# A change to a kernel

A Trainium2 kernel in Tile for eight cores. Each change is traced through the code before it is run; then its result is given, and at the end why.

## The inputs

From the reference program:

~~~python
kernel_name = 'mk_xattn_ffn_d2_seqx_r8_6b52ad'
~~~

The reference program's inputs, by name, type and shape, before any split over the cores:

~~~text
x: bfloat16 [8, 128, 512]
ctx_4096: bfloat16 [8, 128, 512]
L0_xattn_Wt: bfloat16 [128, 128]
L0_xattn_Wp: bfloat16 [128, 128]
L0_xattn_Wg: bfloat16 [128, 128]
L0_xattn_Wz: bfloat16 [128, 16]
L0_xattn_gn_w: bfloat16 [128]
L0_xattn_gn_b: bfloat16 [128]
L0_ffn_weight_q: bfloat16 [512, 512]
L0_ffn_fp8_scales: bfloat16 [2048]
L0_ffn_bias: bfloat16 [512]
L1_xattn_Wq: bfloat16 [1536, 512]
L1_xattn_Wk: bfloat16 [384, 512]
L1_xattn_Wv: bfloat16 [384, 512]
L1_xattn_Wo: bfloat16 [512, 1536]
L1_ffn_kernel: bfloat16 [512, 512]
L1_ffn_bias: bfloat16 [512]
~~~

## The kernel

This version passes the check below.

~~~python
import math
from contextlib import ExitStack
import concourse.bass as bass
import concourse.tile as tile
from concourse import mybir
BF = mybir.dt.bfloat16
F16 = mybir.dt.float16
F32 = mybir.dt.float32
ALU = mybir.AluOpType
ACT = mybir.ActivationFunctionType
AX = mybir.AxisListType
ET = mybir.EngineType
MAGIC = 12582912.0
HB = 1536.0
def input_shard_spec():
    m = ("core_a", "core_b", "hbm")
    return {
        "x": (m, None, None),
        "ctx_4096": (m, None, None),
        "L1_xattn_Wq": (m, None),
        "L1_xattn_Wo": (m, None),
        "L1_ffn_kernel": (None, m),
    }
def kernel(tc, ins, outs):
    nc = tc.nc
    V, A, G, T, S = nc.vector, nc.scalar, nc.gpsimd, nc.tensor, nc.sync
    out = outs[0]
    es = ExitStack()
    with (
        tc.sbuf_pool(name="w", bufs=1) as wp,
        tc.sbuf_pool(name="wk", bufs=2) as sp,
        tc.psum_pool(name="pt", bufs=3) as ptp,
        tc.psum_pool(name="pm", bufs=2) as pmp,
        tc.psum_pool(name="pw", bufs=1) as pwp,
        tc.psum_pool(name="ps", bufs=2) as psp,
        tc.manual_schedule(engines={ET.PE, ET.DVE, ET.Activation, ET.Pool, ET.SP}),
    ):
        def sb(shape, dt, name):
            return wp.tile(shape, dt, name=name)
        def col(name, n=1):
            return wp.tile([128, n], F32, name=name)
        cs = sb([128, 512], BF, "cs")
        xs = sb([128, 512], BF, "xs")
        w0 = {n: sb([128, 128], BF, "n" + n) for n in ("Wp", "Wg", "Wt")}
        wz = sb([128, 16], BF, "wz")
        gnw = sb([128, 1], BF, "gnw")
        gnb = sb([128, 1], BF, "gnb")
        wqn = sb([128, 4, 512], BF, "wqn")
        fsc = sb([128, 4, 4], BF, "fsc")
        b0 = sb([128, 512], BF, "b0")
        b1 = sb([128, 512], BF, "b1")
        wkn = sb([128, 3, 512], BF, "wkn")
        wvn = sb([128, 3, 512], BF, "wvn")
        wqs = sb([96, 2, 512], BF, "wqs")
        wos = sb([64, 1536], BF, "wos")
        kns = sb([128, 4, 64], BF, "kns")
        wqt = sb([128, 4, 2, 96], BF, "wqt")
        wot = sb([128, 12 * 64 + 12], BF, "wot")
        kdt = sb([128, 4, 64], BF, "kdt")
        wqT = sb([128, 8, 4 * 2 * 96], BF, "wqT")
        woT = sb([128, 8, 12 * 64 + 12], BF, "woT")
        kd = sb([128, 8, 4 * 64], BF, "kd")
        evs = [sb([128, 8, 256], BF, f"every{i}") for i in range(2)]
        cc = es.enter_context(tc.collective(replica_groups=[list(range(8))],
                                            shared_outs=[wqT[:], woT[:], kd[:], evs[0][:], evs[1][:]], sems=5))
        S.dma_start(out=cs[:], in_=ins["ctx_4096"][0])
        A.dma_start(out=w0["Wg"][:], in_=ins["L0_xattn_Wg"][:, :])
        S.dma_start(out=xs[:], in_=ins["x"][0])
        A.dma_start(out=wz[:], in_=ins["L0_xattn_Wz"][:, :])
        S.dma_start(out=wqs[:], in_=ins["L1_xattn_Wq"][:, :].rearrange("(b p) k -> p b k", p=96))
        S.dma_start(out=w0["Wp"][:], in_=ins["L0_xattn_Wp"][:, :])
        A.dma_start(out=w0["Wt"][:], in_=ins["L0_xattn_Wt"][:, :])
        A.dma_start(out=fsc[:], in_=ins["L0_ffn_fp8_scales"][:].rearrange("(b p k) -> p b k", p=128, k=4))
        A.dma_start(out=gnw[:], in_=ins["L0_xattn_gn_w"][:].rearrange("(p o) -> p o", o=1))
        nc.scalar.preload_act_table_set("natural_log_exp_and_others")
        S.dma_start(out=wqn[:], in_=ins["L0_ffn_weight_q"][:, :].rearrange("(b p) k -> p b k", p=128))
        S.dma_start(out=wos[:], in_=ins["L1_xattn_Wo"][:, :])
        S.dma_start(out=wkn[:], in_=ins["L1_xattn_Wk"][:, :].rearrange("(b p) k -> p b k", p=128))
        S.dma_start(out=wvn[:], in_=ins["L1_xattn_Wv"][:, :].rearrange("(b p) k -> p b k", p=128))
        wzb = sb([128, 8, 16], BF, "wzb")
        idf = sb([128, 128], F32, "idf")
        gm = sb([128, 8, 16], F32, "gm")
        idb = sb([128, 128], BF, "idb")
        idh = sb([128, 128], F16, "idh")
        wrm = sb([128, 512], BF, "wrm")
        o512 = sb([128, 1], BF, "o512")
        eps = col("eps")
        hb = col("hb")
        vv = sb([128, 2, 4, 97], BF, "vv")
        V.memset(wrm[:], 1.0)
        V.memset(eps[:], 1e-5)
        V.memset(o512[:], 1.0 / 512.0)
        V.memset(hb[:], MAGIC)
        V.memset(vv[:, :, :, 96:97], 1.0)
        G.memset(idf[:], 0.0)
        G.affine_select(out=idf[:], in_=idf[:], compare_op=ALU.not_equal, fill=1.0, base=0,
                        pattern=[[-1, 128]], channel_multiplier=1)
        G.memset(gm[:], 1.0 / 16.0)
        G.affine_select(out=gm[:], in_=gm[:], compare_op=ALU.is_ge, fill=0.0, base=0,
                        pattern=[[-16, 8], [0, 16]], channel_multiplier=1)
        G.affine_select(out=gm[:], in_=gm[:], compare_op=ALU.is_ge, fill=0.0, base=15,
                        pattern=[[16, 8], [0, 16]], channel_multiplier=-1)
        G.tensor_tensor(wzb[:], gm[:], wz[:].unsqueeze(1).to_broadcast([128, 8, 16]), ALU.mult)
        G.dma_start(out=gnb[:], in_=ins["L0_xattn_gn_b"][:].rearrange("(p o) -> p o", o=1))
        G.dma_start(out=kns[:], in_=ins["L1_ffn_kernel"][:, :].rearrange("(b p) f -> p b f", p=128))
        G.dma_start(out=b0[:], in_=ins["L0_ffn_bias"][:].rearrange("(o n) -> o n", o=1).to_broadcast([128, 512]))
        G.dma_start(out=b1[:], in_=ins["L1_ffn_bias"][:].rearrange("(o n) -> o n", o=1).to_broadcast([128, 512]))
        V.tensor_copy(idb[:], idf[:])
        V.tensor_copy(idh[:], idf[:])
        gmf = gm[:].rearrange("p a b -> p (a b)")
        def flat(t):
            return t[:].rearrange("p a b -> p (a b)")
        dm = pwp.tile([128, 512], F32, name="pw")
        def warm(n, t=None):
            for _ in range(n):
                T.matmul((t or dm)[:], lhsT=wrm[:, :128], rhs=wrm[:], start=True, stop=True)
        def tr(srcs, dt=BF):
            p = ptp.tile([128, 1024], dt, name="ptp")
            for i, s in enumerate(srcs):
                T.transpose(p[:, i * 128:(i + 1) * 128], s, (idb if dt is BF else idh)[:])
            return p
        nsc = -1.0 / math.sqrt(96.0)
        def bcast(dst, src, j):
            return cc.remote_dma_broadcast_einops(dst[:], src, remote_sem=cc.sems[j], repeat="R p f -> S p R f")
        junk = sb([128, 512], BF, "junk")
        sc_j = sb([128, 512], BF, "scj")
        warm(4)
        cst = col("cst", 6)
        cmv = col("cmv", 2)
        st = col("xst", 6)
        mv = col("xmv", 2)
        csc = sb([128, 512], BF, "csc")
        cmb = sb([128, 1], BF, "cmb")
        wgT = sb([128, 128], BF, "wgT")
        wzT = sb([128, 128], BF, "wzT")
        uT = sb([128, 128], BF, "uT")
        wpT = sb([128, 128], BF, "wpT")
        gsb = sb([128, 512], F32, "gsb")
        xh = sb([128, 512], BF, "xh")
        lx = col("lx")
        rx = col("rx")
        p = tr([w0["Wg"][:]])
        V.bn_stats(cst[:], cs[:])
        V.bn_aggr(cmv[:], cst[:])
        V.tensor_copy(wgT[:], p[:, :128])
        V.bn_stats(st[:], xs[:])
        V.tensor_scalar(csc[:], cs[:], cmv[:, 0:1], None, ALU.subtract)
        V.bn_aggr(mv[:], st[:])
        V.tensor_copy(cmb[:], cmv[:, 0:1])
        A.activation(lx[:], mv[:, 1:2], ACT.Ln, bias=eps[:])
        A.activation(rx[:], lx[:], ACT.Exp, scale=-0.5)
        pgg = pmp.tile([128, 512], F32, name="pm")
        T.matmul(pgg[:], lhsT=wgT[:], rhs=cs[:], start=True, stop=True)
        pz_ = tr([flat(wzb)])
        V.tensor_copy(wzT[:], pz_[:, :128])
        p = tr([w0["Wp"][:]])
        V.tensor_copy(wpT[:], p[:, :128])
        pz = psp.tile([128, 128], F32, name="ps")
        T.matmul(pz[:], lhsT=w0["Wt"][:], rhs=wzT[:], start=True, stop=True)
        A.copy(uT[:], pz[:])
        V.tensor_scalar(xh[:], xs[:], mv[:, 0:1], rx[:], ALU.subtract, ALU.mult)
        A.copy(gsb[:], pgg[:])
        pwq = ptp.tile([128, 4, 2, 96], BF, name="ptp")
        def q_tr(d):
            for b in range(2):
                T.transpose(pwq[:, d, b, :], wqs[:, b, d * 128:(d + 1) * 128], idb[:96, :96])
        q_tr(0)
        q_tr(1)
        pu = psp.tile([128, 512], F32, name="ps")
        T.matmul(pu[:], lhsT=uT[:], rhs=csc[:], start=True, stop=True)
        pp = pmp.tile([128, 512], F32, name="pm")
        T.matmul(pp[:], lhsT=wpT[:], rhs=xh[:], start=True, stop=True)
        pub = pmp.tile([128, 1], F32, name="pm")
        T.matmul(pub[:], lhsT=uT[:], rhs=cmb[:], start=True, stop=True)
        umv = col("umv", 4)
        A.activation(sc_j[:], pu[:], ACT.Square, accum_out=umv[:, 2:3])
        arow = col("arow")
        V.scalar_tensor_tensor(junk[:], pp[:], 1.0, gsb[:], ALU.mult, ALU.mult, accum_out=arow[:])
        V.tensor_copy(umv[:, 0:1], pub[:])
        V.tensor_scalar(umv[:, 3:4], umv[:, 0:1], umv[:, 0:1], None, ALU.mult)
        V.scalar_tensor_tensor(umv[:, 1:2], umv[:, 2:3], 1.0 / 512, umv[:, 3:4], ALU.mult, ALU.add)
        wd = sb([128, 4, 4, 128], BF, "wd")
        fs32 = col("fs32", 4)
        V.tensor_copy(fs32[:], fsc[:, 2, :])
        def wd_block(b, eng, k0=0, k1=4):
            eng.tensor_tensor(wd[:, b, k0:k1], wqn[:, b, k0 * 128:k1 * 128].rearrange("p (k c) -> p k c", k=k1 - k0),
                              fsc[:, b, k0:k1].unsqueeze(2).to_broadcast([128, k1 - k0, 128]), ALU.mult)
        wd_block(0, G)
        wd_block(1, G)
        for k in range(3):
            A.activation(wd[:, 2, k, :], wqn[:, 2, k * 128:(k + 1) * 128], ACT.Copy, scale=fs32[:, k:k + 1])
        q_tr(2)
        q_tr(3)
        warm(1)
        cT = sb([128, 4, 128], BF, "cT")
        pa_ = pmp.tile([128, 1], F32, name="pm")
        T.matmul(pa_[:], lhsT=gmf, rhs=arow[:], start=True, stop=True)
        pg = psp.tile([128, 2], F32, name="ps")
        T.matmul(pg[:], lhsT=gmf, rhs=umv[:, 0:2], start=True, stop=True)
        pc = tr([cs[:, i * 128:(i + 1) * 128] for i in range(4)])
        warm(1)
        gs = col("gs", 4)
        at = col("at", 6)
        wd_block(3, V)
        A.activation(at[:, 0:1], pa_[:], ACT.Square, scale=256.0)
        A.activation(gs[:, 2:3], pg[:, 0:1], ACT.Square)
        V.tensor_scalar(gs[:, 3:4], pg[:, 1:2], gs[:, 2:3], 0.0, ALU.subtract, ALU.max)
        A.activation(at[:, 1:2], at[:, 0:1], ACT.Ln, scale=gs[:, 3:4], bias=eps[:])
        A.activation(at[:, 2:3], at[:, 1:2], ACT.Exp, scale=-0.5)
        wd_block(2, V, 3, 4)
        al = col("al")
        base = sb([128, 512], F32, "base")
        V.scalar_tensor_tensor(base[:], xs[:], mv[:, 0:1], csc[:], ALU.subtract, ALU.add)
        gnw32 = col("gnw32")
        V.tensor_scalar(gnw32[:], gnw[:], 256.0, None, ALU.mult)
        V.scalar_tensor_tensor(al[:], pa_[:], at[:, 2:3], gnw32[:], ALU.mult, ALU.mult)
        x1b = sb([128, 512], BF, "x1b")
        V.scalar_tensor_tensor(x1b[:], pu[:], al[:], base[:], ALU.mult, ALU.add)
        base2 = sb([128, 512], F32, "base2")
        G.tensor_tensor(base2[:], base[:], b0[:], ALU.add)
        A.activation(wqt[:].rearrange("p a b c -> p (a b c)"), pwq[:].rearrange("p a b c -> p (a b c)"), ACT.Copy, scale=nsc)
        inc_q = bcast(wqT, wqt[:].rearrange("p a b c -> p (a b c)"), 0)
        A.copy(flat(cT), pc[:, :512])
        wkT = sb([128, 4, 384], BF, "wkT")
        wvT = sb([128, 4, 384], BF, "wvT")
        kT = sb([96, 4, 256], BF, "kT")
        kvs = [(dst, src[:, b, d * 128:(d + 1) * 128]) for dst, src in ((wkT, wkn), (wvT, wvn))
               for d in range(4) for b in range(3)]
        def kv_tr(j):
            return tr([s for _, s in kvs[j * 8:j * 8 + 8]])
        def kv_ev(j, p):
            if j == 0:
                A.copy(flat(wkT)[:, 0:1024], p[:])
            elif j == 1:
                V.tensor_copy(flat(wkT)[:, 1024:1536], p[:, :512])
                A.copy(flat(wvT)[:, 0:512], p[:, 512:])
            else:
                A.copy(flat(wvT)[:, 512:1536], p[:])
        def k_mm(xT, j, hs, eng=None):
            pk = pmp.tile([96, 4, 128], F32, name="pm") if j else psp.tile([96, 4, 128], F32, name="ps")
            for i, h in enumerate(hs):
                for d in range(4):
                    T.matmul(pk[:, i, :], lhsT=wkT[:, d, h * 96:(h + 1) * 96], rhs=xT[:, d, :],
                             start=d == 0, stop=d == 3)
            (V.tensor_copy if eng is V else A.copy)(kT[:, hs[0]:hs[-1] + 1, j * 128:(j + 1) * 128], pk[:, :len(hs), :])
        pvs = []
        def vv_ev(eng=V):
            pv, j = pvs.pop()
            (A.copy if eng is A else V.tensor_copy)(vv[:, j, :, 0:96], pv[:])
        def vv_mm(xT, j, eng, ev=True):
            pv = pmp.tile([128, 4, 96], F32, name="pm") if j else psp.tile([128, 4, 96], F32, name="ps")
            for d in range(4):
                T.matmul(pv[:].rearrange("p a b -> p (a b)"), lhsT=xT[:, d, :], rhs=wvT[:, d, :], start=d == 0, stop=d == 3)
            pvs.append((pv, j))
            if ev:
                vv_ev(eng)
        wdT = sb([128, 4, 512], BF, "wdT")
        pwd = [ptp.tile([128, 2, 4, 128], BF, name="ptp") for _ in range(2)]
        for bs_ in ((0, 2, 3), (1,)):
            for k2 in range(2):
                for b in bs_:
                    for k in range(2):
                        T.transpose(pwd[k2][:, k, b, :], wd[:, b, k2 * 2 + k, :], idb[:])
        A.copy(wdT[:, 0:2, :].rearrange("p a b -> p (a b)"), pwd[0][:].rearrange("p a b c -> p (a b c)"))
        V.tensor_copy(wdT[:, 2:4, :].rearrange("p a b -> p (a b)"), pwd[1][:].rearrange("p a b c -> p (a b c)"))
        V.tensor_copy(gs[:, 0:1], pg[:, 0:1])
        p = tr([x1b[:, i * 128:(i + 1) * 128] for i in range(4)])
        x1T = sb([128, 4, 128], BF, "x1T")
        V.tensor_copy(flat(x1T), p[:, :512])
        p0 = kv_tr(0)
        py = psp.tile([128, 512], F32, name="ps")
        for k in range(4):
            T.matmul(py[:], lhsT=x1T[:, k, :], rhs=wdT[:, k, :], start=k == 0, stop=k == 3)
        ssq = col("ssq", 3)
        A.activation(sc_j[:], x1b[:], ACT.Square, accum_out=ssq[:, 0:1])
        A.activation(ssq[:, 1:2], ssq[:, 0:1], ACT.Ln, scale=1.0 / 512, bias=eps[:])
        r1 = col("r1")
        A.activation(r1[:], ssq[:, 1:2], ACT.Exp, scale=-0.5)
        x1p = sb([128, 512], F32, "x1p")
        V.scalar_tensor_tensor(x1p[:], pu[:], al[:], base2[:], ALU.mult, ALU.add)
        U16 = mybir.dt.uint16
        kab = sb([128, 4, 64], BF, "kab")
        km = sb([128, 3, 64], BF, "km")
        am = wp.tile([64, 3], F32, name="am")
        kt = sb([128, 4, 64], F32, "kt")
        kR = sb([128, 2, 64], F32, "kR")
        def kq_a0():
            V.tensor_scalar(kab[:].bitcast(U16), kns[:].bitcast(U16), 0x7FFF, None, ALU.bitwise_and)
            V.tensor_tensor(km[:, 0:2, :], kab[:, 0:2, :], kab[:, 2:4, :], ALU.max)
            V.tensor_tensor(km[:, 2, :], km[:, 0, :], km[:, 1, :], ALU.max)
        def kq_a1():
            pk_ = ptp.tile([64, 128], BF, name="ptp")
            T.transpose(pk_[:], km[:, 2, :], idb[:])
            V.tensor_reduce(am[:, 0:1], pk_[:], axis=AX.X, op=ALU.max)
            V.tensor_scalar(am[:, 1:2], am[:, 0:1], 1e-30, 1.0 / 127.0, ALU.max, ALU.mult)
            V.reciprocal(am[:, 2:3], am[:, 1:2])
        def kq_b():
            pR = pmp.tile([128, 2, 64], F32, name="pm")
            for j in range(2):
                T.matmul(pR[:, j, :], lhsT=am[:, 1 + j:2 + j].to_broadcast([64, 128]), rhs=idf[:64, :64], start=True, stop=True)
            A.copy(kR[:], pR[:])
            G.tensor_tensor(kt[:], kns[:], kR[:, 1, :].unsqueeze(1).to_broadcast([128, 4, 64]), ALU.mult)
            G.tensor_scalar(kt[:], kt[:], MAGIC, -MAGIC, ALU.add, ALU.add)
            G.tensor_tensor(kdt[:], kt[:], kR[:, 0, :].unsqueeze(1).to_broadcast([128, 4, 64]), ALU.mult)
        kv_ev(0, p0)
        kq_a0()
        p1 = kv_tr(1)
        A.copy(flat(wkT)[:, 1024:1536], p1[:, :512])
        p2 = kv_tr(2)
        x2 = sb([128, 512], F32, "x2")
        bmv = col("bmv", 6)
        V.scalar_tensor_tensor(x2[:], py[:], r1[:], x1p[:], ALU.mult, ALU.add, accum_out=bmv[:, 2:3])
        V.tensor_scalar(bmv[:, 3:4], bmv[:, 2:3], bmv[:, 2:3], -1.0 / (512.0 * 512.0), ALU.mult, ALU.mult)
        V.tensor_scalar(bmv[:, 0:1], bmv[:, 2:3], 1.0 / 512, None, ALU.mult)
        V.tensor_scalar(bmv[:, 4:5], bmv[:, 3:4], eps[:], None, ALU.add)
        A.activation(sc_j[:], x2[:], ACT.Square, accum_out=bmv[:, 5:6])
        l2 = col("l2")
        r2 = col("r2")
        A.activation(l2[:], bmv[:, 5:6], ACT.Ln, scale=1.0 / 512, bias=bmv[:, 4:5])
        A.activation(r2[:], l2[:], ACT.Exp, scale=-0.5)
        V.tensor_copy(flat(wvT)[:, 0:512], p1[:, 512:])
        kq_a1()
        k_mm(cT, 0, [0, 1, 2, 3])
        V.tensor_copy(flat(wvT)[:, 512:1536], p2[:])
        x2n = sb([128, 512], BF, "x2n")
        xT2 = sb([128, 4, 128], BF, "xT2")
        pxs = []
        for j in range(2):
            h = slice(256 * j, 256 * j + 256)
            V.tensor_scalar(x2n[:, h], x2[:, h], bmv[:, 0:1], r2[:], ALU.subtract, ALU.mult)
            pxs.append(tr([x2n[:, i * 128:(i + 1) * 128] for i in range(2 * j, 2 * j + 2)]))
        for j in range(2):
            (A.copy if j else V.tensor_copy)(flat(xT2)[:, 256 * j:256 * j + 256], pxs[j][:, :256])
        vv_mm(cT, 0, A)
        cc.wait_inc(cc.sems[0], inc_q, acquire=[wqT[:]])
        R = col("R", 4)
        G.tensor_tensor(R[:, 0:1], umv[:, 0:1], gs[:, 0:1], ALU.subtract)
        G.tensor_tensor(R[:, 0:1], R[:, 0:1], al[:], ALU.mult)
        G.tensor_tensor(R[:, 1:2], mv[:, 0:1], gnb[:], ALU.add)
        G.tensor_tensor(R[:, 1:2], R[:, 1:2], cmv[:, 0:1], ALU.add)
        G.tensor_tensor(R[:, 2:3], R[:, 1:2], R[:, 0:1], ALU.add)
        qT = sb([96, 16, 128], BF, "qT")
        osb = sb([128, 16, 96], BF, "osb")
        of = flat(osb)
        oT = sb([128, 12, 128], BF, "oT")
        mn = col("mn", 16)
        rs = col("rs", 16)
        def q_half(g, u, eng):
            pq = ptp.tile([96, 2, 128], F32, name="ptp")
            for i in range(2):
                h = g * 4 + u * 2 + i
                for d in range(4):
                    o = (d * 2 + h % 2) * 96
                    T.matmul(pq[:, i, :], lhsT=wqT[:, h // 2, o:o + 96], rhs=xT2[:, d, :], start=d == 0, stop=d == 3)
            (V.tensor_copy if eng is V else A.copy)(qT[:, g * 4 + u * 2:g * 4 + u * 2 + 2, :], pq[:])
        def q_mm(g, eng=None):
            pq = pmp.tile([96, 4, 128], F32, name="pm")
            for i in range(4):
                h = g * 4 + i
                for d in range(4):
                    o = (d * 2 + h % 2) * 96
                    T.matmul(pq[:, i, :], lhsT=wqT[:, h // 2, o:o + 96], rhs=xT2[:, d, :], start=d == 0, stop=d == 3)
            (V.tensor_copy if eng is V else A.copy)(qT[:, g * 4:g * 4 + 4, :], pq[:])
        Ps, PTs = {}, {}
        def s_half(g, u):
            if u == 0:
                Ps[g] = sp.tile([128, 4, 256], BF, name="P")
            ps = psp.tile([128, 2, 256], F32, name="ps")
            for i in range(2):
                T.matmul(ps[:, i, :], lhsT=qT[:, g * 4 + u * 2 + i, :], rhs=kT[:, g, :], start=True, stop=True)
            h0 = g * 4 + u * 2
            V.tensor_reduce(mn[:, h0:h0 + 2], ps[:], axis=AX.X, op=ALU.min)
            for i in range(2):
                A.activation(Ps[g][:, u * 2 + i, :], ps[:, i, :], ACT.Exp, bias=mn[:, h0 + i:h0 + i + 1], scale=-1.0)
        def s_mm(g):
            s_half(g, 0)
            s_half(g, 1)
        def p_tr(g):
            P = Ps[g]
            p = tr([P[:, i, s * 128:(s + 1) * 128] for i in range(4) for s in range(2)])
            PT = sp.tile([128, 8, 128], BF, name="PT")
            V.tensor_copy(flat(PT), p[:])
            PTs[g] = PT
        def v_mm(g):
            PT = PTs[g]
            po = pmp.tile([128, 4, 97], F32, name="pm")
            for i in range(4):
                for s in range(2):
                    T.matmul(po[:, i, :], lhsT=PT[:, i * 2 + s, :], rhs=vv[:, s, g, :], start=s == 0, stop=s == 1)
            V.reciprocal(rs[:, g * 4:g * 4 + 4], po[:, :, 96])
            V.tensor_tensor(osb[:, g * 4:g * 4 + 4, :], po[:, :, 0:96],
                            rs[:, g * 4:g * 4 + 4].unsqueeze(2).to_broadcast([128, 4, 96]), ALU.mult)
        def o_tr(g):
            p = tr([of[:, i * 128:(i + 1) * 128] for i in range(3 * g, 3 * g + 3)])
            A.copy(oT[:, 3 * g:3 * g + 3, :].rearrange("p a b -> p (a b)"), p[:, :384])
        def w_mm(g):
            for k in range(3 * g, 3 * g + 3):
                T.matmul(pw[:].rearrange("p (r n) -> p r n", r=8), lhsT=oT[:, k, :],
                         rhs=woT[:, :, k * 64:(k + 1) * 64], start=k == 0, stop=k == 8)
        bq = sb([128, 512], F32, "bq")
        bs = col("bs", 3)
        def kw_bias(i):
            if i == 0:
                V.tensor_reduce(bs[:, 2:3], b1[:], axis=AX.X, op=ALU.max, apply_absolute_value=True)
                V.tensor_scalar(bs[:, 0:1], bs[:, 2:3], 1e-30, 1.0 / 32767.0, ALU.max, ALU.mult)
                V.reciprocal(bs[:, 1:2], bs[:, 0:1])
            else:
                G.tensor_scalar(bq[:], b1[:], bs[:, 1:2], MAGIC, ALU.mult, ALU.add)
                G.tensor_scalar(bq[:], bq[:], -MAGIC, bs[:, 0:1], ALU.add, ALU.mult)
        wob = sb([128, 12], BF, "wob")
        wob32 = col("wob32", 12)
        k_mm(xT2, 1, [0], V)
        q_half(0, 0, A)
        q_half(0, 1, V)
        k_mm(xT2, 1, [1], A)
        s_half(0, 0)
        s_half(0, 1)
        q_half(1, 0, V)
        q_half(1, 1, V)
        vv_mm(xT2, 1, V, False)
        s_mm(1)
        p_tr(0)
        q_mm(2)
        k_mm(xT2, 1, [2, 3], A)
        vv_ev()
        s_mm(2)
        po_ = pwp.tile([128, 12, 64], BF, name="pw")
        for k in range(12):
            T.transpose(po_[:, k, :], wos[:, k * 128:(k + 1) * 128], idb[:64, :64])
        pom = pmp.tile([128, 12], F32, name="pm")
        for k in range(12):
            T.matmul(pom[:, k:k + 1], lhsT=wos[:, k * 128:(k + 1) * 128], rhs=o512[:64], start=True, stop=True)
        V.tensor_copy(wot[:, 0:768], flat(po_))
        V.tensor_copy(wot[:, 768:780], pom[:])
        inc_o = bcast(woT, wot[:], 1)
        kq_b()
        inc_k = bcast(kd, flat(kdt), 2)
        q_mm(3)
        p_tr(1)
        v_mm(0)
        o_tr(0)
        kw_bias(0)
        s_mm(3)
        p_tr(2)
        v_mm(1)
        o_tr(1)
        kw_bias(1)
        cc.wait_inc(cc.sems[1], inc_o, acquire=[woT[:]])
        pw = pwp.tile([128, 512], F32, name="pw")
        cc.wait_inc(cc.sems[2], inc_k, acquire=[kd[:]])
        V.tensor_reduce(wob32[:], woT[:, :, 768:780].rearrange("p r k -> p k r"), axis=AX.X, op=ALU.add)
        V.tensor_copy(wob[:], wob32[:])
        w_mm(0)
        v_mm(2)
        p_tr(3)
        o_tr(2)
        w_mm(1)
        v_mm(3)
        w_mm(2)
        x2w = sb([128, 512], F32, "x2w")
        V.tensor_tensor(x2w[:], pw[:], x2[:], ALU.add)
        o_tr(3)
        pm3 = pmp.tile([128, 1], F32, name="pm")
        for k in range(12):
            T.matmul(pm3[:], lhsT=oT[:, k, :], rhs=wob[:, k:k + 1], start=k == 0, stop=k == 11)
        pw3 = [psp.tile([128, 256], F32, name="ps") for j in range(2)]
        HV = (slice(0, 256), slice(256, 512))
        HG = (slice(0, 256), slice(256, 513))
        c = col("c", 16)
        V.tensor_scalar(c[:, 0:1], pm3[:], bmv[:, 0:1], None, ALU.add)
        x3 = sb([128, 513], F32, "x3")
        G.memset(x3[:, 512:513], 127e-30)
        for j in range(2):
            for k in range(9, 12):
                T.matmul(pw3[j][:].rearrange("p (r n) -> p r n", r=4), lhsT=oT[:, k, :],
                         rhs=woT[:, 4 * j:4 * j + 4, k * 64:(k + 1) * 64], start=k == 9, stop=k == 11)
            V.scalar_tensor_tensor(x3[:, HV[j]], pw3[j][:], c[:, 0:1], x2w[:, HV[j]], ALU.subtract, ALU.add)
        dm2 = pwp.tile([128, 512], F32, name="pw")
        warm(5, dm2)
        G.tensor_tensor(R[:, 3:4], R[:, 2:3], c[:, 0:1], ALU.add)
        for j in range(2):
            V.tensor_reduce(c[:, 4 + j:5 + j], x3[:, HG[j]], axis=AX.X, op=ALU.max, apply_absolute_value=True)
        V.tensor_scalar(c[:, 6:7], c[:, 4:5], c[:, 5:6], 1.0 / 127.0, ALU.max, ALU.mult)
        V.reciprocal(c[:, 7:8], c[:, 6:7])
        xr = sb([128, 512], F16, "xr")
        for j in range(2):
            V.tensor_scalar(xr[:, HV[j]], x3[:, HV[j]], c[:, 7:8], HB, ALU.mult, ALU.add)
        A.activation(sc_j[:], x3[:, 0:512], ACT.Square, accum_out=c[:, 8:9])
        A.activation(c[:, 9:10], c[:, 8:9], ACT.Ln, scale=1.0 / 512, bias=eps[:])
        A.activation(c[:, 10:11], c[:, 9:10], ACT.Exp, scale=-0.5)
        A.activation(c[:, 11:12], c[:, 10:11], ACT.Copy, scale=c[:, 6:7])
        xT3 = sb([128, 4, 128], BF, "xT3")
        for j in range(2):
            warm(1, dm2)
            p = tr([xr[:, i * 128:(i + 1) * 128] for i in range(2 * j, 2 * j + 2)], F16)
            V.tensor_scalar(flat(xT3)[:, HV[j]], p[:, :256], HB, None, ALU.subtract)
        warm(1, dm2)
        pf = [pmp.tile([128, 256], F32, name="pm") for j in range(2)]
        for kk in range(2):
            for j in range(2):
                for k in range(2 * kk, 2 * kk + 2):
                    T.matmul(pf[j][:].rearrange("p (r n) -> p r n", r=4), lhsT=xT3[:, k, :],
                             rhs=kd[:, 4 * j:4 * j + 4, k * 64:(k + 1) * 64], start=k == 0, stop=k == 3)
        y = sb([128, 513], F32, "y")
        G.memset(y[:, 512:513], 127e-30)
        ym = col("ym", 6)
        for j in range(2):
            V.scalar_tensor_tensor(y[:, HV[j]], pf[j][:], c[:, 11:12], bq[:, HV[j]], ALU.mult, ALU.add)
        for j in range(2):
            V.tensor_reduce(ym[:, j:j + 1], y[:, HG[j]], axis=AX.X, op=ALU.max, apply_absolute_value=True)
        V.tensor_scalar(ym[:, 4:5], ym[:, 0:1], ym[:, 1:2], 1.0 / 127.0, ALU.max, ALU.mult)
        V.tensor_scalar(ym[:, 3:4], ym[:, 4:5], -HB, R[:, 3:4], ALU.mult, ALU.add)
        V.reciprocal(ym[:, 2:3], ym[:, 4:5])
        x3p = sb([128, 512], F32, "x3p")
        yr = sb([128, 512], F16, "yr")
        for j in range(2):
            if j == 0:
                A.activation(x3p[:, HV[j]], x3[:, HV[j]], ACT.Identity, bias=ym[:, 3:4])
            else:
                G.tensor_scalar(x3p[:, HV[j]], x3[:, HV[j]], ym[:, 3:4], None, ALU.add)
            V.tensor_scalar(yr[:, HV[j]], y[:, HV[j]], ym[:, 2:3], HB, ALU.mult, ALU.add)
        incs = []
        for j in range(2):
            mine = sb([128, 256], BF, f"mine{j}")
            V.scalar_tensor_tensor(mine[:], yr[:, HV[j]], ym[:, 4:5], x3p[:, HV[j]], ALU.mult, ALU.add)
            incs.append(bcast(evs[j], mine[:], 3 + j))
        def store(j):
            for r in range(2):
                (S if r else A).dma_start(out=out[4 * r:4 * r + 4, :, HV[j]].rearrange("r p f -> p r f"),
                                          in_=evs[j][:, 4 * r:4 * r + 4, :])
        for j in range(2):
            cc.wait_inc(cc.sems[3 + j], incs[j], acquire=[evs[j][:]])
            if j == 1:
                es.close()
            store(j)
~~~

## The check

Each version is built for the chip and then run in the instruction-level simulator with its race detector on. The run must end, and the outputs must be finite and agree with the reference within bounds. A version can fail by a data race, a semaphore race, a deadlock, NaN or inf, wrong values, a read of memory that it has not written, or a refusal by the build. The simulator fills memory that was never written with NaN and refuses most reads of bytes that still belong to an earlier tile. Tile gives a tile its slot at its first write; tiles of one tag take their slots in the order in which the code first writes them, while other ready work may be reordered; a deadlock over slots is found when the kernel is built. The race detector takes semaphore waits and drains, with what follows from them, as order. Queue order serves between TensorE's matmuls and transposes, except in the row-tile case below; on another engine it does not order a compute instruction's write after an earlier compute instruction's read, whatever the distance. It also counts as data races, when nothing orders them, two engines on one PSUM bank and 32-partition quadrant, reads included; two matmuls from different row tiles of one tiling mode into one bank and quadrant; and two Pool instructions in which different Q7 cores both read or both write the same 16 partitions, the cores being counted from each operand's start partition. A wait on an engine's compute instruction covers its earlier compute instructions. Most reads of SBUF or PSUM bytes last written under another tensor's name are refused, padding included.

## Change 1, to the kernel above

~~~diff
--- before.py
+++ after.py
@@ -70,10 +70,10 @@
         S.dma_start(out=wqs[:], in_=ins["L1_xattn_Wq"][:, :].rearrange("(b p) k -> p b k", p=96))
         S.dma_start(out=w0["Wp"][:], in_=ins["L0_xattn_Wp"][:, :])
         A.dma_start(out=w0["Wt"][:], in_=ins["L0_xattn_Wt"][:, :])
-        A.dma_start(out=fsc[:], in_=ins["L0_ffn_fp8_scales"][:].rearrange("(b p k) -> p b k", p=128, k=4))
-        A.dma_start(out=gnw[:], in_=ins["L0_xattn_gn_w"][:].rearrange("(p o) -> p o", o=1))
         nc.scalar.preload_act_table_set("natural_log_exp_and_others")
+        S.dma_start(out=fsc[:], in_=ins["L0_ffn_fp8_scales"][:].rearrange("(b p k) -> p b k", p=128, k=4))
         S.dma_start(out=wqn[:], in_=ins["L0_ffn_weight_q"][:, :].rearrange("(b p) k -> p b k", p=128))
+        S.dma_start(out=gnw[:], in_=ins["L0_xattn_gn_w"][:].rearrange("(p o) -> p o", o=1))
         S.dma_start(out=wos[:], in_=ins["L1_xattn_Wo"][:, :])
         S.dma_start(out=wkn[:], in_=ins["L1_xattn_Wk"][:, :].rearrange("(b p) k -> p b k", p=128))
         S.dma_start(out=wvn[:], in_=ins["L1_xattn_Wv"][:, :].rearrange("(b p) k -> p b k", p=128))
@@ -169,19 +169,21 @@
         pu = psp.tile([128, 512], F32, name="ps")
         T.matmul(pu[:], lhsT=uT[:], rhs=csc[:], start=True, stop=True)
         pp = pmp.tile([128, 512], F32, name="pm")
-        T.matmul(pp[:], lhsT=wpT[:], rhs=xh[:], start=True, stop=True)
         pub = pmp.tile([128, 1], F32, name="pm")
         T.matmul(pub[:], lhsT=uT[:], rhs=cmb[:], start=True, stop=True)
+        T.matmul(pp[:], lhsT=wpT[:], rhs=xh[:], start=True, stop=True)
         umv = col("umv", 4)
         A.activation(sc_j[:], pu[:], ACT.Square, accum_out=umv[:, 2:3])
         arow = col("arow")
-        V.scalar_tensor_tensor(junk[:], pp[:], 1.0, gsb[:], ALU.mult, ALU.mult, accum_out=arow[:])
         V.tensor_copy(umv[:, 0:1], pub[:])
         V.tensor_scalar(umv[:, 3:4], umv[:, 0:1], umv[:, 0:1], None, ALU.mult)
-        V.scalar_tensor_tensor(umv[:, 1:2], umv[:, 2:3], 1.0 / 512, umv[:, 3:4], ALU.mult, ALU.add)
-        wd = sb([128, 4, 4, 128], BF, "wd")
         fs32 = col("fs32", 4)
         V.tensor_copy(fs32[:], fsc[:, 2, :])
+        gnw32 = col("gnw32")
+        V.tensor_scalar(gnw32[:], gnw[:], 256.0, None, ALU.mult)
+        V.scalar_tensor_tensor(umv[:, 1:2], umv[:, 2:3], 1.0 / 512, umv[:, 3:4], ALU.mult, ALU.add)
+        V.scalar_tensor_tensor(junk[:], pp[:], 1.0, gsb[:], ALU.mult, ALU.mult, accum_out=arow[:])
+        wd = sb([128, 4, 4, 128], BF, "wd")
         def wd_block(b, eng, k0=0, k1=4):
             eng.tensor_tensor(wd[:, b, k0:k1], wqn[:, b, k0 * 128:k1 * 128].rearrange("p (k c) -> p k c", k=k1 - k0),
                               fsc[:, b, k0:k1].unsqueeze(2).to_broadcast([128, k1 - k0, 128]), ALU.mult)
@@ -194,16 +196,16 @@
         warm(1)
         cT = sb([128, 4, 128], BF, "cT")
         pa_ = pmp.tile([128, 1], F32, name="pm")
-        T.matmul(pa_[:], lhsT=gmf, rhs=arow[:], start=True, stop=True)
         pg = psp.tile([128, 2], F32, name="ps")
         T.matmul(pg[:], lhsT=gmf, rhs=umv[:, 0:2], start=True, stop=True)
+        T.matmul(pa_[:], lhsT=gmf, rhs=arow[:], start=True, stop=True)
         pc = tr([cs[:, i * 128:(i + 1) * 128] for i in range(4)])
         warm(1)
         gs = col("gs", 4)
         at = col("at", 6)
         wd_block(3, V)
+        A.activation(gs[:, 2:3], pg[:, 0:1], ACT.Square)
         A.activation(at[:, 0:1], pa_[:], ACT.Square, scale=256.0)
-        A.activation(gs[:, 2:3], pg[:, 0:1], ACT.Square)
         V.tensor_scalar(gs[:, 3:4], pg[:, 1:2], gs[:, 2:3], 0.0, ALU.subtract, ALU.max)
         A.activation(at[:, 1:2], at[:, 0:1], ACT.Ln, scale=gs[:, 3:4], bias=eps[:])
         A.activation(at[:, 2:3], at[:, 1:2], ACT.Exp, scale=-0.5)
@@ -211,8 +213,6 @@
         al = col("al")
         base = sb([128, 512], F32, "base")
         V.scalar_tensor_tensor(base[:], xs[:], mv[:, 0:1], csc[:], ALU.subtract, ALU.add)
-        gnw32 = col("gnw32")
-        V.tensor_scalar(gnw32[:], gnw[:], 256.0, None, ALU.mult)
         V.scalar_tensor_tensor(al[:], pa_[:], at[:, 2:3], gnw32[:], ALU.mult, ALU.mult)
         x1b = sb([128, 512], BF, "x1b")
         V.scalar_tensor_tensor(x1b[:], pu[:], al[:], base[:], ALU.mult, ALU.add)
@@ -298,6 +298,8 @@
             pR = pmp.tile([128, 2, 64], F32, name="pm")
             for j in range(2):
                 T.matmul(pR[:, j, :], lhsT=am[:, 1 + j:2 + j].to_broadcast([64, 128]), rhs=idf[:64, :64], start=True, stop=True)
+            return pR
+        def kq_c(pR):
             A.copy(kR[:], pR[:])
             G.tensor_tensor(kt[:], kns[:], kR[:, 1, :].unsqueeze(1).to_broadcast([128, 4, 64]), ALU.mult)
             G.tensor_scalar(kt[:], kt[:], MAGIC, -MAGIC, ALU.add, ALU.add)
@@ -305,11 +307,11 @@
         kv_ev(0, p0)
         kq_a0()
         p1 = kv_tr(1)
-        A.copy(flat(wkT)[:, 1024:1536], p1[:, :512])
         p2 = kv_tr(2)
         x2 = sb([128, 512], F32, "x2")
         bmv = col("bmv", 6)
         V.scalar_tensor_tensor(x2[:], py[:], r1[:], x1p[:], ALU.mult, ALU.add, accum_out=bmv[:, 2:3])
+        V.tensor_copy(flat(wkT)[:, 1024:1536], p1[:, :512])
         V.tensor_scalar(bmv[:, 3:4], bmv[:, 2:3], bmv[:, 2:3], -1.0 / (512.0 * 512.0), ALU.mult, ALU.mult)
         V.tensor_scalar(bmv[:, 0:1], bmv[:, 2:3], 1.0 / 512, None, ALU.mult)
         V.tensor_scalar(bmv[:, 4:5], bmv[:, 3:4], eps[:], None, ALU.add)
@@ -321,7 +323,14 @@
         V.tensor_copy(flat(wvT)[:, 0:512], p1[:, 512:])
         kq_a1()
         k_mm(cT, 0, [0, 1, 2, 3])
-        V.tensor_copy(flat(wvT)[:, 512:1536], p2[:])
+        A.copy(flat(wvT)[:, 512:1536], p2[:])
+        po_ = pwp.tile([128, 12, 64], BF, name="pw")
+        for k in range(12):
+            T.transpose(po_[:, k, :], wos[:, k * 128:(k + 1) * 128], idb[:64, :64])
+        pom = pmp.tile([128, 12], F32, name="pm")
+        for k in range(12):
+            T.matmul(pom[:, k:k + 1], lhsT=wos[:, k * 128:(k + 1) * 128], rhs=o512[:64], start=True, stop=True)
+        pR = kq_b()
         x2n = sb([128, 512], BF, "x2n")
         xT2 = sb([128, 4, 128], BF, "xT2")
         pxs = []
@@ -412,50 +421,43 @@
         k_mm(xT2, 1, [0], V)
         q_half(0, 0, A)
         q_half(0, 1, V)
+        V.tensor_copy(wot[:, 0:768], flat(po_))
+        V.tensor_copy(wot[:, 768:780], pom[:])
+        inc_o = bcast(woT, wot[:], 1)
+        kq_c(pR)
+        inc_k = bcast(kd, flat(kdt), 2)
         k_mm(xT2, 1, [1], A)
         s_half(0, 0)
         s_half(0, 1)
         q_half(1, 0, V)
         q_half(1, 1, V)
-        vv_mm(xT2, 1, V, False)
+        k_mm(xT2, 1, [2, 3], V)
         s_mm(1)
         p_tr(0)
         q_mm(2)
-        k_mm(xT2, 1, [2, 3], A)
-        vv_ev()
+        q_mm(3)
         s_mm(2)
-        po_ = pwp.tile([128, 12, 64], BF, name="pw")
-        for k in range(12):
-            T.transpose(po_[:, k, :], wos[:, k * 128:(k + 1) * 128], idb[:64, :64])
-        pom = pmp.tile([128, 12], F32, name="pm")
-        for k in range(12):
-            T.matmul(pom[:, k:k + 1], lhsT=wos[:, k * 128:(k + 1) * 128], rhs=o512[:64], start=True, stop=True)
-        V.tensor_copy(wot[:, 0:768], flat(po_))
-        V.tensor_copy(wot[:, 768:780], pom[:])
-        inc_o = bcast(woT, wot[:], 1)
-        kq_b()
-        inc_k = bcast(kd, flat(kdt), 2)
-        q_mm(3)
         p_tr(1)
+        vv_mm(xT2, 1, V)
+        s_mm(3)
         v_mm(0)
+        p_tr(2)
+        kw_bias(0)
+        v_mm(1)
+        kw_bias(1)
         o_tr(0)
-        kw_bias(0)
-        s_mm(3)
-        p_tr(2)
-        v_mm(1)
-        o_tr(1)
-        kw_bias(1)
         cc.wait_inc(cc.sems[1], inc_o, acquire=[woT[:]])
         pw = pwp.tile([128, 512], F32, name="pw")
         cc.wait_inc(cc.sems[2], inc_k, acquire=[kd[:]])
+        w_mm(0)
+        p_tr(3)
+        v_mm(2)
+        o_tr(1)
+        w_mm(1)
+        v_mm(3)
         V.tensor_reduce(wob32[:], woT[:, :, 768:780].rearrange("p r k -> p k r"), axis=AX.X, op=ALU.add)
         V.tensor_copy(wob[:], wob32[:])
-        w_mm(0)
-        v_mm(2)
-        p_tr(3)
         o_tr(2)
-        w_mm(1)
-        v_mm(3)
         w_mm(2)
         x2w = sb([128, 512], F32, "x2w")
         V.tensor_tensor(x2w[:], pw[:], x2[:], ALU.add)
~~~

### Trace

1. The hunks, in the diff's order.
 - Input DMAs: `fsc` and `gnw` move from A's queue to S's.
 - PE order: `pub` is now written before `pp` (tag `pm`). `gnw32` and `fs32` move up on V, and the `junk` product moves after the umv statistics.
 - `pg` (tag `ps`) is written before `pa_` (`pm`). The two Square activations swap.
 - The old `gnw32` lines go.
 - `kq_b` is split: the matmuls return `pR`, and `kq_c(pR)` does the A copy and the Pool work.
 - The copy of p1 into wkT moves from A to V, after `x2`.
 - The copy of p2 into wvT moves from V to A. `po_` (`pw`), `pom` (`pm`) and `pR` (`pm`) are now written before `x2n`.
 - Attention order: the wot copies, both broadcasts and `kq_c` sit after `q_half(0, 1, V)`; `k_mm(xT2, 1, [2, 3], V)` and `q_mm(3)` come earlier, `vv_mm(xT2, 1, V)` later; `wob` is formed after `v_mm(3)`.

2. DMAs. Does any reader of `fsc` or `gnw` precede its load? Both loads stand in the prologue under the same tile names. The first readers, `V.tensor_copy(fs32[:], fsc[:, 2, :])` and `V.tensor_scalar(gnw32[:], gnw[:], ...)`, come later, and Tile generates the semaphores for the tracked dependency. Closed.

3. Tag `pm` at `pub`/`pp`, two slots. First writes run pgg, pub, pp, pa_. pgg takes one slot and pub the other. pp can take the slot of pgg, whose only reader, `A.copy(gsb[:], pgg[:])`, stands earlier. pa_ then needs pub or pp released: `V.tensor_copy(umv[:, 0:1], pub[:])` and the `junk` line, the readers, both stand before it. The `junk` line needs gsb and pp, both produced ahead of it. Closed.

4. `pg` before `pa_`. The `ps` tiles run pz, pu, pg. pz is read by `A.copy(uT[:], pz[:])` before. pg reads `umv[:, 0:2]`, both columns written by V before. `gs[:, 2:3]` and `at[:, 0:1]` are independent, and gnw32 is written before `al`. Closed.

5. wkT and wvT copies. p1 is read by V twice, at 1024:1536 of wkT and 0:512 of wvT, and p2 by A. Both copies write before `k_mm(cT, 0, ...)` and `vv_mm(cT, 0, A)` respectively. The `pt` tiles near here are p0, p1, p2, then the transpose tile of `kq_a1`, with three slots. p0 is read by A in `kv_ev(0, p0)` earlier, so the fourth tile has a slot. The two `pxs` tiles need p1 and p2 or the kq_a1 tile gone, and all of their readers stand earlier. Closed.

6. Tag `pw`, one slot. `dm` is last written by the `warm(1)` after `pc`, and has no reader. `po_` follows it: [128, 12, 64] bf16 is 1536 bytes, one bank. `pw` is written in `w_mm(0)`, after `V.tensor_copy(wot[:, 0:768], flat(po_))`. The later `warm` calls use `dm2`. Closed.

7. Tag `pm` around the moved `pom` and `pR`. At `pom`, the earlier holders pp and pa_ both have readers already issued (the `junk` line, then `A.activation(at[:, 0:1], pa_[:], ...)` and the `al` line). So pom takes one slot and pR the other. The calls between are `vv_mm(cT, 0, A)` and `k_mm(cT, 0, ...)`, whose j is 0, so they use `ps`, and the x2n transposes use `pt`. No pm tile is released or taken there.

8. The next pm tile is `k_mm(xT2, 1, [0], V)`: `pk = pmp.tile([96, 4, 128], F32, name="pm") if j else ...` with j = 1. Is a slot free? The reader of pom is `V.tensor_copy(wot[:, 768:780], pom[:])`; the reader of pR is `A.copy(kR[:], pR[:])` in `kq_c`. Both are written after `k_mm(xT2, 1, [0], V)`, `q_half(0, 0, A)` and `q_half(0, 1, V)`. Occupancy at pk is therefore 2 of 2, with neither release yet issued.

9. Can V get to the pom copy first? In written order V has the kT copy of pk, then the qT copy of q_half(0, 1), then the two wot copies. The kT copy waits for the PE matmuls into pk, which wait for a pm slot. V therefore stands before the pom copy.

10. Can A free pR instead? A's written order is the qT copy of `q_half(0, 0, A)`, then `A.copy(kR[:], pR[:])`. The q_half matmuls are on PE behind pk's matmuls. PE stands at pk, so A stands at the qT copy and never comes to pR. The cycle is closed on both slots: PE waits for V or A, and both wait for PE.

11. Does scheduling break the cycle? `tc.manual_schedule(engines={ET.PE, ET.DVE, ET.Activation, ET.Pool, ET.SP})` names every engine involved, which reads as keeping written order there. If ready work could still be pulled ahead, the pom copy (ready once the pom matmuls end) could free a slot. The body of that call is not printed, so some doubt stays. In the earlier version the wot copies and `kq_b` preceded the next pm tile, `q_mm(3)`, so no such hold existed.

12. Remaining places. `k_mm(xT2, 1, [2, 3], V)` writes kT heads 2 and 3 before `s_mm(2)` and `s_mm(3)`. `vv_mm(xT2, 1, V)` writes vv j = 1 before `v_mm(0)`. P and PT have two slots each: `s_mm(2)` takes P0's slot after `p_tr(0)`, `s_mm(3)` takes P1's after `p_tr(1)`, and PT2 at `p_tr(2)` takes PT0's after `v_mm(0)`. `wob` is written before `pm3` uses it, after the wait on sems[1] with woT acquired. The broadcasts keep semaphores 1 and 2 with the same waits. These close.

13. Weighing: no race or unwritten read was found. The one fault is the pm tag: pom and pR hold both slots while pk is to be written before either is read. Under written order the wait is circular on every schedule and would be met when the kernel is built. The forecast is a deadlock over slots; the only escape is reordering on manually scheduled engines.

Verdict before the run: it deadlocks (chance of passing: 8 in 100).

### Result

The version deadlocked.

~~~text
concourse.bass_interp.DeadlockException: Deadlock detected!
Tile pm_474 (needed by I-475, InstMatmult from kernel.py::243) is waiting for a slot of tag 'pm' (without tag= or offset=, a tile's tag is its name) of pool 'pm' (bufs=2); all of that tag's slots are held by pm_424, pm_437.
If the tiles on a line above must be live at the same time, raise bufs= for their tag or give some of them another tag.
Core 0, ins I-476, InstMatmult from kernel.py::243 deadlocked waiting for instruction I-475, InstMatmult from kernel.py::243 to start in instruction I-476
Core 0, ins I-477, InstMatmult from kernel.py::243 deadlocked waiting for instruction I-476, InstMatmult from kernel.py::243 to start in instruction I-477
Core 0, ins I-479, InstTensorCopy from kernel.py::245 deadlocked waiting for instruction I-478, InstMatmult from kernel.py::243 to complete in instruction I-479
Core 0, ins I-481, InstMatmult from kernel.py::363 deadlocked waiting for instruction I-478, InstMatmult from kernel.py::243 to start in instruction I-481
Core 0, ins I-482, InstMatmult from kernel.py::363 deadlocked waiting for instruction I-481, InstMatmult from kernel.py::363 to start in instruction I-482
Core 0, ins I-483, InstMatmult from kernel.py::363 deadlocked waiting for instruction I-482, InstMatmult from kernel.py::363 to start in instruction I-483
Core 0, ins I-486, InstMatmult from kernel.py::363 deadlocked waiting for instruction I-485, InstMatmult from kernels/tile
~~~

## Trying a fix

Step 8 found it: pm_474, first written at I-475 (kernel.py::243, the matmul of `k_mm(xT2, 1, [0], V)`), finds both `pm` slots held by pm_424 and pm_437, likely `pom` and `pR`. Reading `pom` before that call supplies one slot; `kq_c` can stay put.

~~~diff
--- before.py
+++ after.py
@@ -419,9 +419,9 @@
         wob = sb([128, 12], BF, "wob")
         wob32 = col("wob32", 12)
+        V.tensor_copy(wot[:, 768:780], pom[:])
         k_mm(xT2, 1, [0], V)
         q_half(0, 0, A)
         q_half(0, 1, V)
         V.tensor_copy(wot[:, 0:768], flat(po_))
-        V.tensor_copy(wot[:, 768:780], pom[:])
         inc_o = bcast(woT, wot[:], 1)
         kq_c(pR)
~~~

V now reads `pom` before it waits for the first `pk`, so that tile takes the freed slot. `pR` keeps the other until `kq_c`, which still precedes `k_mm(xT2, 1, [1], A)`. Both halves of `wot` are written before its broadcast. Later `pm` tiles each have an earlier reader to free a slot, and `pt`, `ps`, `P` and `PT` recount without a cycle. The remaining risk is a race hidden in the reordered attention part. Chance of passing: 90 in 100.

The patched version passed the check.

The run confirms that one freed `pm` slot is enough: `pR` keeps the other, and `kq_c` stays where the change put it. The patch cures the fault. It gives up a small part of the change, since V must now finish the `pom` copy before the first kT copy and can no longer leave it until after `q_half(0, 1, V)`. The patched version was not run on a chip, and no run tested a single hunk alone.

## Why change 1 failed

The rule is in the message: a tile waits until a slot of its tag is free, and the pool `pmp` has `bufs=2`. Two unread tiles therefore hold back a third of the tag, and the wait never ends when each reader's engine must first pass an instruction that waits for that third tile. In the kernel before the change, the read of `pom` stood in written order before `kq_b` wrote `pR`, and `pR` was read inside `kq_b` itself, so the two never had to wait unread across a third tile.

On a chip. The build stops while the instructions are being ordered, so no program exists and nothing reaches a chip.

The trace in hindsight. The forecast was right, and by the real cause. Step 8 decided it; steps 9 and 10 closed the circle through V and A. I-479 is V's kT copy, held by the matmuls into pk; I-481 is the first `q_half` matmul, held on PE behind them, and A's qT copy needs it. A's own line is not among those printed.

Step 7 is false in "The calls between are `vv_mm(cT, 0, A)` and `k_mm(cT, 0, ...)`": that `k_mm` stands before `pom`, not between `pR` and the next `pm` tile. It uses `ps`, so the count of `pm` slots stands.

Step 11 left a doubt over `tc.manual_schedule`, whose body is not printed. The result settles it, since no reordering freed a slot. The patched version passed with the one copy moved ahead in written order, which agrees with that reading.

To carry over. When a change writes a PSUM tile earlier but leaves its reader late, count the tiles of that tag live at every first write between them against `bufs`, and check whether the reader's engine must first pass an instruction that waits for the blocked tile.
